# A change to a kernel

A Trainium2 kernel in raw Bass. Each change is traced through the code before it is run; then its result is given, and at the end why.

## The inputs

From the reference program:

~~~python
kernel_name = 'mk_conv_preact_d2_conv_nchw256_49dd4a'
_drawn_inputs = setup_inputs
def setup_inputs(seed: int = 0):
    np.random.seed(seed)
    _w = jnp.asarray
    def _rec_inputs():
        import jax
        import jax.numpy as jnp
        _gk = jax.random.key(seed)
        x = -0.0002023 + 1 * jax.random.normal(jax.random.fold_in(_gk, 1), (8, 256, 56, 56), jnp.float32)
        return x
    x = _rec_inputs()
    def _L0_conv_setup():
        import jax, jax.numpy as jnp
        import numpy as np
        KH, KW = (3, 3)
        PAD = 1
        STRIDE = 1
        IN_CH, OUT_CH = (256, 256)
        SPARSITY = 0.9
        key = jax.random.key(seed)
        kx, kw, km = jax.random.split(key, 3)
        x = jax.random.normal(kx, (8, IN_CH, 56, 56), dtype=jnp.float32)
        in_feats = IN_CH * KH * KW
        w_dense = jax.random.normal(kw, (OUT_CH, in_feats), dtype=jnp.float32) * 0.05
        mask = (jax.random.uniform(km, (OUT_CH, in_feats)) > SPARSITY).astype(jnp.float32)
        weight = w_dense * mask
        return {'x': x, 'weight': weight}
    _L0_conv_all = _L0_conv_setup()
    _L0_conv_in = {k: v for k, v in _L0_conv_all.items() if k in ('weight', )}
    del _L0_conv_all
    def _L1_conv_setup():
        import jax, jax.numpy as jnp
        from jax import lax
        import numpy as np
        WS = 4
        DIM = 8
        HEADS = 32
        TOT = 256
        CIN = 256
        COUT = 256
        NS = 1
        BN_EPS = 1e-05
        def _avg_pool5(x):
            s = lax.reduce_window(x, 0.0, lax.add, (1, 1, 5, 5), (1, 1, 1, 1), [(0, 0), (0, 0), (2, 2), (2, 2)])
            return s / 25.0
        key = jax.random.key(seed)
        k0, k1, k2 = jax.random.split(key, 3)
        B, H, W = (4, 192, 192)
        x = jax.random.normal(k0, (B, CIN, H, W), jnp.float32)
        qkv_w = jax.random.normal(k1, (3 * TOT, CIN), jnp.float32) * 0.02
        proj_w = jax.random.normal(k2, (COUT, TOT * (1 + NS)), jnp.float32) * 0.02
        bn_gamma = jnp.ones((COUT,), jnp.float32)
        bn_beta = jnp.zeros((COUT,), jnp.float32)
        bn_mean = jnp.zeros((COUT,), jnp.float32)
        bn_var = jnp.ones((COUT,), jnp.float32)
        return {'x': x, 'qkv_w': qkv_w, 'proj_w': proj_w, 'bn_gamma': bn_gamma, 'bn_beta': bn_beta, 'bn_mean': bn_mean, 'bn_var': bn_var}
    _L1_conv_all = _L1_conv_setup()
    _L1_conv_in = {k: v for k, v in _L1_conv_all.items() if k in ('qkv_w', 'proj_w', 'bn_gamma', 'bn_beta', 'bn_mean', 'bn_var', )}
    del _L1_conv_all
    return {
        "x": x,
        "L0_conv_weight": _L0_conv_in["weight"],
        "L1_conv_qkv_w": _L1_conv_in["qkv_w"],
        "L1_conv_proj_w": _L1_conv_in["proj_w"],
        "L1_conv_bn_gamma": _L1_conv_in["bn_gamma"],
        "L1_conv_bn_beta": _L1_conv_in["bn_beta"],
        "L1_conv_bn_mean": _L1_conv_in["bn_mean"],
        "L1_conv_bn_var": _L1_conv_in["bn_var"],
    }
def setup_inputs(seed=0):
    import zlib
    import numpy as np
    out = dict(_drawn_inputs(seed))
    spreads = {'L1_conv_bn_gamma': (1.0, 0.6),
     'L1_conv_bn_beta': (0.0, 0.1),
     'L1_conv_bn_mean': (0.0, 0.1),
     'L1_conv_bn_var': (1.0, 0.6)}
    factors = {}
    for name, (base, spread) in spreads.items():
        noise = np.random.default_rng([zlib.crc32(name.encode()), seed]).standard_normal(out[name].shape)
        drawn = base * np.exp(spread * noise) if base else spread * noise
        out[name] = jnp.asarray(drawn.astype(out[name].dtype))
    for name, factor in factors.items():
        out[name] = (out[name] * factor).astype(out[name].dtype)
    return out
~~~

## The kernel

This version passes the check below. Parts that the changes do not touch are left out, as marked.

~~~python
import numpy as np
import concourse.bass as bass
from concourse import mybir
from contextlib import ExitStack
F32 = mybir.dt.float32
F32R = mybir.dt.float32r
ALU = mybir.AluOpType
ACT = mybir.ActivationFunctionType
AXIS = mybir.AxisListType
B, C, H, W = 8, 256, 56, 56
P = 128
KT = C // P
MT = C // P
HW = H * W
TAPS = 3
PADW = W + 2
PRODUCTS = (1, 2, 0, 3)
PARTS = ((0, 0), (0, 1), (1, 0))
PAIRS = W // 2
CONV_H = 14
CONV_CHUNKS = H // CONV_H
CONV_IN = CONV_H + 2
CONV_N = CONV_H * PAIRS
CONV_D = KT * CONV_IN * PAIRS
CONV_STEPS = CONV_CHUNKS * len(PRODUCTS)
ALL_STEPS = B * CONV_STEPS
XP_STEPS = 2 * CONV_CHUNKS - 1
TAPS_K = KT * TAPS * C
WS = 4
TOK = WS * WS
WIN_PER_ROW = W // WS
ROWS = H // WS
ROW_TOK = WIN_PER_ROW * TOK
NWIN = 8
TT = NWIN * TOK
WINDOWS = ROWS * WIN_PER_ROW
TILES = -(-WINDOWS // NWIN)
CHUNKS = 7
CHUNK = HW // CHUNKS
DIM = 8
G = 2 * C // P
QUADS = P // 32
HEADS_Q = 32 // DIM
PLACES = 4
QW = HEADS_Q * (DIM + 1)
HEADS_B = G * HEADS_Q
SLOTS = NWIN + 1
GN_GROUP = C // 32
GN_EPS = 1e-5
BN_EPS = 1e-5
DEN_EPS = 1e-15
POOL_SCALE = 1.0 / 25.0
HEAD_ROWS = ROWS - 2
HEAD = HEAD_ROWS * ROW_TOK
DMA = 16
WARM_GROUP_NORM, WARM_FIRST_TILE, WARM_START = 4, 16, 22
CONSTS = 10
BANK_Q = 0
BANK_KV = 1
BANK_O = 2
BANK_A = 4
BANK_G = 2
BANK_IDLE = 3
BANK_C = ((4, 5), (6, 7))
def tile_units(t):
    return 2 if (t + 1) * NWIN <= WINDOWS else 1
def parts_of_tile(t):
    first, end = t * NWIN, min((t + 1) * NWIN, WINDOWS)
    while first < end:
        row, col = divmod(first, WIN_PER_ROW)
        n = min(end - first, WIN_PER_ROW - col)
        yield row, col, n, first - t * NWIN
        first += n
STATS_AT = {(1 + (i + 1) // 4, (i + 1) % 4): i for i in range(CHUNKS)}
LOOPED = TILES - 3
def gn0_of(img):
    return 2 * img - 1 if img else 0
def gn1_of(img):
    return 2 * img + 2 if img < B - 1 else 2 * img + 1
def build(nc, x, w_conv, w_q, w_kv, w_proj, bn, gavg, pool_m, ident, hmask, vinit, out):
    ctx = ExitStack()
    with ctx:
        def sb(name, shape, dtype=F32):
            return ctx.enter_context(nc.sbuf_tensor(name, shape, dtype))
        def sem(name):
            return ctx.enter_context(nc.semaphore(name))
# ... lines 87 to 89 left out
        wp = sb("wp", [P, QUADS, C])
# ... lines 91 to 123 left out
        ve = sb("ve", [TT, 2, PLACES, 2, C // DIM * (DIM + 1)])
        kvm = sb("kvm", [P, 2, 2, 2 * PLACES * QW])
        den = sb("den", [TT, 2, 2 * HEADS_B])
        rcp = sb("rcp", [TT, 2, 2 * HEADS_B])
        ao = sb("ao", [TT, 4 * P])
        at = sb("at", [P, QUADS, 2, TT])
        yb = sb("yb", [P, MT, TT])
        ps = ctx.enter_context(nc.psum_tensor("ps", [P, 8, 512], F32))
        xp_flat = xp[:].rearrange("p k y x -> p (k y x)")
        kvm_flat = kvm[:].rearrange("p h r c -> p (h r c)")
        wkv_raw = kvm_flat[:, 0:KT * 2 * C].rearrange("p (k o) -> p k o", k=KT)
        poolm_raw = kvm_flat[0:TT, KT * 2 * C:KT * 2 * C + TT]
        wspace = xs[:, 1].rearrange("p k n -> p (k n)")
# ... lines 137 to 142 left out
        w_loaded = sem("w_loaded")
# ... lines 144 to 157 left out
        v_ready = sem("v_ready")
        vp_ready = sem("vp_ready")
        q_ready = sem("q_ready")
        qraw_ready = sem("qraw_ready")
        at_ready = sem("at_ready")
        y_ready = sem("y_ready")
# ... lines 164 to 169 left out
        conv_added = sem("conv_added")
# ... lines 171 to 183 left out
        xh_low = sem("xh_low")
        kv_low = sem("kv_low")
        att_w_low = sem("att_w_low")
        masked = sem("masked")
        den_ready = sem("den_ready")
        rcp_ready = sem("rcp_ready")
        ao_ready = sem("ao_ready")
# ... lines 191 to 193 left out
        out_ready = sem("out_ready")
        block = ctx.enter_context(nc.Block())
        def xs_row(img, mt, row):
            return xs[:, img % 2, mt, row * ROW_TOK:(row + 1) * ROW_TOK]
        def held(eng, value):
            return value if isinstance(value, int) else eng.to_reg(value)
# ... lines 200 to 235 left out
        def _(pe):
            def keep_warm(n, bank=BANK_IDLE):
                for _ in range(n):
                    nc.tensor.matmul(ps[:, bank, :], wkv[:, 0, 0, 0:P], wkv[:, 0, 0, :], start=True, stop=True)
            def product(v, mt):
                kk = v % len(PRODUCTS)
                k = PRODUCTS[kk]
                if v < len(PRODUCTS):
                    pe.wait_ge(w_ready, kk + 1)
                pe.wait_ge(d_low, v + 1)
                pe.wait_ge(conv_added, 2 * v + mt + 1)
                n = 0
                for part_w, part_d in PARTS:
                    for kt in range(KT):
                        for dy in range(TAPS):
                            d0 = (kt * CONV_IN + dy) * PAIRS
                            last = nc.tensor.matmul(
                                ps[:, BANK_C[kk % 2][mt], 0:CONV_N],
                                wc[:, part_w, k, kt * TAPS + dy, mt * P:(mt + 1) * P],
                                dp[:, kk % 2, part_d, d0:d0 + CONV_N],
                                start=(n == 0), stop=(n == len(PARTS) * KT * TAPS - 1))
                            n += 1
                last.then_inc(conv_done, 1)
            def group_sum(n, s):
                pe.wait_ge(gn_in, 2 * n + s + 1)
                src = mv[:, :, 0] if s == 0 else dev[:, 1, :]
                nc.tensor.matmul(ps[:, BANK_G, s * KT:(s + 1) * KT], gav[:], src,
                                 start=True, stop=True).then_inc(gsum_done, 1)
            def keys_values(n, e):
                pe.wait_ge(xh_low, n)
                for i, (part_w, part_x) in enumerate(PARTS):
                    for kt in range(KT):
                        last = nc.tensor.matmul(ps[0:TT, BANK_KV, :], xt[:, part_x, e, kt, :], wkv[:, part_w, kt, :],
                                                start=(i == 0 and kt == 0), stop=(i == len(PARTS) - 1 and kt == KT - 1))
                last.then_inc(kv_done, 1)
            def q_of_tile(e):
                for mt in range(MT):
                    for kt in range(KT):
                        last = nc.tensor.matmul(ps[:, BANK_Q, mt * TT:(mt + 1) * TT],
                                                wq[:, kt, mt * P:(mt + 1) * P], xh[:, e, kt, :],
                                                start=(kt == 0), stop=(kt == KT - 1))
                last.then_inc(q_done, 1)
            def pooled(n):
                pe.wait_ge(kv_low, n)
                for part in range(2):
                    last = nc.tensor.matmul(ps[0:TT, BANK_KV, :], poolm[:], kv_part[:, part, :],
                                            start=(part == 0), stop=(part == 1))
                last.then_inc(pool_done, 1)
            def keys_times_values(h, e, units):
                for gg in range(2):
                    for r in range(units):
                        for q in range(QUADS):
                            k0 = h * C + gg * P + 32 * q
                            v0 = (gg * QUADS + q) * QW
                            last = nc.tensor.matmul(
                                ps[32 * q:32 * q + 32, BANK_A + 2 * h + r, gg * PLACES * QW:(gg + 1) * PLACES * QW],
                                kr[64 * r:64 * r + 64, e, k0:k0 + 32],
                                ve[64 * r:64 * r + 64, e, :, h, v0:v0 + QW], start=True, stop=True)
                last.then_inc(ktv_done, 1)
            def attend(e, units):
                for u in range(units):
                    for g in range(G):
                        for r in range(2):
                            for c in range(4):
                                w = 4 * u + c
                                k0 = ((g % 2) * PLACES + c) * QW
                                last = nc.tensor.matmul(
                                    ps[32 * c:32 * c + 32, BANK_O + r, (u * G + g) * QW:(u * G + g + 1) * QW],
                                    qs[64 * r:64 * r + 64, g, e, w * 32:w * 32 + 32],
                                    kvm[64 * r:64 * r + 64, g // 2, u, k0:k0 + QW],
                                    start=True, stop=True)
                last.then_inc(att_done, 1)
            def project(e, units):
                n = units * TT // 2
                for mt in range(MT):
                    for q in range(QUADS):
                        last = nc.tensor.matmul(ps[:, BANK_Q, mt * TT:mt * TT + n],
                                                wp[:, q, mt * P:(mt + 1) * P], at[:, q, e, 0:n],
                                                start=(q == 0), stop=(q == QUADS - 1))
                last.then_inc(proj_done, 1)
            def turn(units):
                for r in range(2):
                    for u in range(units):
                        last = nc.tensor.transpose(ps[:, BANK_O + r, u * P:(u + 1) * P],
                                                   ao[:, (2 * r + u) * P:(2 * r + u + 1) * P], idn[:])
                    last.then_inc(tr_done, 1)
            def tile(T, e, s=None):
                first, final = s == 0, s == TILES - 1
                units = 1 if final else 2
                n0, n1, n2, masks = held(pe, T), held(pe, T + 1), held(pe, T + 2), held(pe, T * 2 + 2)
                pe.wait_ge(w_loaded, DMA)
                pe.wait_ge(v_ready, n1)
                keys_times_values(0, e, units)
                if not first:
                    if not final:
                        pe.wait_ge(xh_low, n2)
                        pe.wait_ge(y_ready, n0)
                        q_of_tile(1 - e)
                    pe.wait_ge(ao_ready, n0)
                    turn(2)
                if not final:
                    pe.wait_ge(vp_ready, n1)
                    keys_values(n2, 1 - e)
                pe.wait_ge(w_loaded, DMA)
                pe.wait_ge(vp_ready, n1)
                keys_times_values(1, e, units)
                if not first:
                    pe.wait_ge(at_ready, n0)
                    if not final:
                        pe.wait_ge(q_ready, n2)
                    else:
                        pe.wait_ge(y_ready, n0)
                    project(1 - e, 2)
                pe.wait_ge(w_loaded, DMA)
                pe.wait_ge(masked, masks)
                pe.wait_ge(q_ready, n1)
                pe.wait_ge(qp_ready, n1)
                attend(e, units)
                if not final:
                    pooled(n2)
            def attention(b):
                t0 = b * TILES
                pe.wait_ge(xh_low, t0 + 2)
                pe.wait_ge(q_ready, t0 + 1)
                q_of_tile(1)
                if b < B - 1:
                    pe.wait_ge(conv_added, 2 * ((b + 1) * CONV_STEPS + len(PRODUCTS)) + 4)
                tile(t0, 0, 0)
                with pe.Fori(0, LOOPED // 2) as i:
                    for e in (1, 0):
                        tile(t0 + i * 2 + (2 - e), e)
                for s in range(LOOPED + 1, TILES):
                    tile(t0 + s, s % 2, s)
            def last_tile(b):
                pe.wait_ge(at_ready, (b + 1) * TILES)
                pe.wait_ge(y_ready, (b + 1) * TILES)
                project(0, 1)
            def first_tile(b):
                pe.wait_ge(xh_low, b * TILES + 1)
                pe.wait_ge(y_ready, b * TILES + 1)
                keys_values(b * TILES + 1, 0)
                q_of_tile(0)
            def later_chunks(b):
                for c in range(1, CONV_CHUNKS):
                    for kk in range(len(PRODUCTS)):
                        v = b * CONV_STEPS + c * len(PRODUCTS) + kk
                        product(v, 0)
                        if b >= 1 and (c, kk) == (1, 0):
                            pe.wait_ge(ao_ready, b * TILES)
                            turn(1)
                        if b + 1 < B and (c, kk) == (CONV_CHUNKS - 1, 1):
                            group_sum(gn0_of(b + 1), 1)
                        product(v, 1)
                        if b >= 1 and (c, kk) == (1, 0):
                            last_tile(b - 1)
                        if b + 1 < B and (c, kk) == (CONV_CHUNKS - 1, 0):
                            group_sum(gn0_of(b + 1), 0)
            def first_chunk(b):
# ... lines 394 to 398 left out
                product(v + 1, 0)
                product(v + 1, 1)
                first_tile(b)
                product(v + 2, 0)
                pooled(b * TILES + 1)
                product(v + 2, 1)
                product(v + 3, 0)
                product(v + 3, 1)
            pe.wait_ge(gav_loaded, DMA)
            for s in range(2):
                group_sum(0, s)
            for _ in range(WARM_START):
                nc.tensor.matmul(ps[:, BANK_IDLE, 0:P], gav[:], gav[:], start=True, stop=True)
            for v in range(len(PRODUCTS)):
                for mt in range(MT):
                    product(v, mt)
            pe.wait_ge(att_w_low, 1)
            pe.wait_ge(c_loaded, CONSTS * DMA)
            for b in range(B):
                later_chunks(b)
                if b + 1 < B:
                    first_chunk(b)
                else:
                    group_sum(gn1_of(b), 0)
                    keep_warm(WARM_GROUP_NORM)
                    group_sum(gn1_of(b), 1)
                    keep_warm(WARM_FIRST_TILE)
                    first_tile(b)
                    keep_warm(WARM_FIRST_TILE)
                    pooled(b * TILES + 1)
                attention(b)
            pe.wait_ge(ao_ready, B * TILES)
            turn(1)
            last_tile(B - 1)
        @block.scalar
        def _(act):
            def root(n):
                act.wait_ge(gn_var, n + 1)
                nc.scalar.activation(dev[:, 3, :], dev[:, 2, :], ACT.Sqrt).then_inc(root_ready, 1)
            def split(v):
                act.wait_ge(d_ready, v + 1)
                if v >= 2:
                    act.wait_ge(conv_done, 2 * v - 2)
                nc.scalar.copy(dp[:, v % 2, 0, :], dt[:, v % 2, :]).then_inc(d_high, 1)
            def split_tile(b, t):
                act.wait_ge(xh_ready, b * TILES + t + 1)
                if t >= 2:
                    act.wait_ge(kv_done, b * TILES + t - 1)
                nc.scalar.copy(xt[:, 0, t % 2], xh[:, t % 2]).then_inc(xh_high, 1)
            def keys_values(b, t):
                act.wait_ge(kv_done, b * TILES + t + 1)
                if t >= 1:
                    act.wait_ge(pool_done, b * TILES + t)
                nc.scalar.copy(kv_part[:, 0, :], ps[0:TT, BANK_KV, :])
                if t >= 2:
                    act.wait_ge(ktv_done, 2 * (b * TILES + t) - 3)
                nc.scalar.activation(kr[:, t % 2, 0:C], ps[0:TT, BANK_KV, 0:C], ACT.Relu)
                for e in range(PLACES):
                    last = nc.scalar.activation(
                        ve[:, t % 2, e, 0].rearrange("p (n m) -> p n m", m=DIM + 1)[:, :, 0:DIM],
                        ps[0:TT, BANK_KV, C:2 * C].rearrange("p (n m) -> p n m", m=DIM),
                        ACT.Copy, scale=vmask[:, e:e + 1])
                last.then_inc(v_ready, 1)
            def pooled_keys_values(b, t):
                act.wait_ge(pool_done, b * TILES + t + 1)
                nc.scalar.activation(kr[:, t % 2, C:2 * C], ps[0:TT, BANK_KV, 0:C], ACT.Relu, scale=POOL_SCALE)
                for e in range(PLACES):
                    last = nc.scalar.activation(
                        ve[:, t % 2, e, 1].rearrange("p (n m) -> p n m", m=DIM + 1)[:, :, 0:DIM],
                        ps[0:TT, BANK_KV, C:2 * C].rearrange("p (n m) -> p n m", m=DIM),
                        ACT.Copy, scale=vmaskp[:, e:e + 1])
                last.then_inc(vp_ready, 1)
            def q_of_tile(b, t):
                act.wait_ge(q_done, b * TILES + t + 1)
                if t >= 1:
                    act.wait_ge(qsum_ready, b * TILES + t)
                nc.scalar.copy(qraw[:], ps[:, BANK_Q, 0:MT * TT]).then_inc(qraw_ready, 1)
                if t >= 2:
                    act.wait_ge(att_done, b * TILES + t - 1)
                for a in range(2):
                    last = nc.scalar.activation(
                        qs[:, 0:MT, t % 2, :].rearrange("p m (w a t) -> p m w a t", a=2, t=TOK)[:, :, :, a, :],
                        ps[:, BANK_Q, 0:MT * TT].rearrange("p (m w t) -> p m w t", m=MT, t=TOK),
                        ACT.Relu, scale=qmask[:, a:a + 1])
                last.then_inc(q_ready, 1)
            def batch_norm(b, t):
                n = tile_units(t) * TT // 2
                act.wait_ge(proj_done, b * TILES + t + 1)
                if t >= 1:
                    act.wait_ge(out_ready, b * TILES + t)
                for mt in range(MT):
                    last = nc.scalar.activation(yb[:, mt, 0:n], ps[:, BANK_Q, mt * TT:mt * TT + n],
                                                ACT.Identity, bias=bns[:, mt:mt + 1], scale=bni[:, mt:mt + 1])
                last.then_inc(y_ready, 1)
            def turned(b, t):
                n = tile_units(t)
                for r in range(2):
                    act.wait_ge(tr_done, 2 * (b * TILES + t) + r + 1)
                    last = nc.scalar.copy(
                        at[:, 2 * r:2 * r + 2, t % 2, 0:n * 64].rearrange("p a (w t) -> p w a t", t=TOK),
                        ps[:, BANK_O + r, 0:n * P].rearrange("p (w a t) -> p w a t", a=2, t=TOK))
                last.then_inc(at_ready, 1)
            def attention(b):
                for s in range(TILES):
                    if s + 1 < TILES:
                        q_of_tile(b, s + 1)
                    if s >= 1:
                        turned(b, s - 1)
                    if s + 1 < TILES:
                        keys_values(b, s + 1)
                    if s + 2 < TILES:
                        split_tile(b, s + 2)
                    if s >= 1:
                        batch_norm(b, s - 1)
                    if s + 1 < TILES:
                        pooled_keys_values(b, s + 1)
            def later_chunks(b):
                for c in range(1, CONV_CHUNKS):
                    for kk in range(len(PRODUCTS)):
                        v = b * CONV_STEPS + c * len(PRODUCTS) + kk
                        if b >= 1 and (c, kk) == (1, 0):
                            turned(b - 1, TILES - 1)
                        if b + 1 < B and (c, kk) == (CONV_CHUNKS - 1, 1):
                            root(gn0_of(b + 1))
                        if v + 2 < ALL_STEPS:
                            split(v + 2)
                        if b >= 1 and (c, kk) == (1, 0):
                            batch_norm(b - 1, TILES - 1)
            def first_chunk(b):
# ... lines 528 to 531 left out
                split_tile(b, 1)
                split(v + 3)
                keys_values(b, 0)
                q_of_tile(b, 0)
                pooled_keys_values(b, 0)
                split(v + 4)
                split(v + 5)
            act.wait_ge(bn_step, 1)
            nc.scalar.activation(bnt[:, 1, :], bnt[:, 0, :], ACT.Sqrt).then_inc(bn_ready, 1)
            act.wait_ge(w_loaded, DMA)
            for n, k in enumerate((0, 3, 1, 2)):
                if n >= 2:
                    act.wait_ge(w_step, n + 2)
                nc.scalar.copy(wc[:, 0, k], wprod[k]).then_inc(w_high, 1)
            root(0)
            for v in range(2):
                split(v)
            act.wait_ge(c_loaded, CONSTS * DMA)
            nc.scalar.copy(wkv[:, 0], wkv_raw).then_inc(att_w_high, 1)
            nc.scalar.copy(poolm[:], poolm_raw).then_inc(y_ready, 1)
            act.wait_ge(bn_step, 9)
            for v in range(len(PRODUCTS)):
                split(v + 2)
            for b in range(B):
# ... lines 556 to 559 left out
                    root(gn1_of(b))
                    split_tile(b, 0)
                    split_tile(b, 1)
                    keys_values(b, 0)
                    q_of_tile(b, 0)
                    pooled_keys_values(b, 0)
                attention(b)
            turned(B - 1, TILES - 1)
            batch_norm(B - 1, TILES - 1)
        @block.vector
        def _(dve):
            def step(n, k, ins):
                ins.then_inc(gn_step, 1)
# ... lines 573 to 607 left out
            def xp_of_chunk(img, c):
                if img or c:
                    dve.wait_ge(d_ready, img * CONV_STEPS + c * len(PRODUCTS))
                if c == 0:
                    for col in (0, PADW - 1):
# ... lines 613 to 622 left out
            def product_inputs(v):
                if v >= ALL_STEPS:
                    return
                (img, c), kk = divmod(v // len(PRODUCTS), CONV_CHUNKS), v % len(PRODUCTS)
                if kk == 0:
                    xp_of_chunk(img, c)
                    dve.wait_ge(xp_ready, img * XP_STEPS + c * 2 + 1)
                if v >= 2:
                    dve.wait_ge(d_low, v - 1)
                d = [xp[:, :, :, j:j + W - 1:2].rearrange("p k y x -> p (k y) x") for j in range(4)]
                in0, in1, op = ((d[0], d[2], ALU.subtract), (d[1], d[2], ALU.add),
                                (d[2], d[1], ALU.subtract), (d[1], d[3], ALU.subtract))[PRODUCTS[kk]]
                nc.vector.tensor_tensor(dt[:, v % 2, :].rearrange("p (y x) -> p y x", x=PAIRS),
                                        in0, in1, op).then_inc(d_ready, 1)
            def low_parts(v):
                if v >= ALL_STEPS:
                    return
                dve.wait_ge(d_high, v + 1)
                nc.vector.tensor_tensor(dp[:, v % 2, 1, :], dt[:, v % 2, :], dp[:, v % 2, 0, :].bitcast(F32),
                                        ALU.subtract).then_inc(d_low, 1)
            def add_product(v, mt):
                (img, c), kk = divmod(v // len(PRODUCTS), CONV_CHUNKS), v % len(PRODUCTS)
                k = PRODUCTS[kk]
                dve.wait_ge(conv_done, 2 * v + mt + 1)
                if kk:
                    dve.wait_ge(conv_added, 2 * v + mt + 3)
                pair = xs[:, img % 2, mt, c * (CONV_H * W):(c + 1) * (CONV_H * W)].rearrange("p (n e) -> p n e", e=2)
                for e, op in {0: ((0, ALU.add),), 1: ((0, ALU.add), (1, ALU.add)),
                              2: ((0, ALU.add), (1, ALU.subtract)), 3: ((1, ALU.subtract),)}[k]:
                    last = nc.vector.tensor_tensor(pair[:, :, e], pair[:, :, e],
                                                   ps[:, BANK_C[kk % 2][mt], 0:CONV_N], op)
                last.then_inc(conv_added, 1)
                if kk == len(PRODUCTS) - 1:
                    dve.wait_ge(conv_added, 2 * v + mt + 5)
                    for half in range(2):
                        o = c * (CONV_H * W) + half * CONV_N
                        last = nc.vector.bn_stats(st1[:, mt, 2 * c + half, :], xs[:, img % 2, mt, o:o + CONV_N])
                    last.then_inc(st1_done, 1)
            def later_chunks(b):
                for c in range(1, CONV_CHUNKS):
                    for kk in range(len(PRODUCTS)):
                        v = b * CONV_STEPS + c * len(PRODUCTS) + kk
                        at = (c, kk) if b + 1 < B else None
                        low_parts(v + 1)
                        if at == (CONV_CHUNKS - 1, 1):
                            group_means(gn0_of(b + 1), gn0)
                        if at == (CONV_CHUNKS - 1, 2):
                            group_norm_end(gn0_of(b + 1), gn0)
                        product_inputs(v + 2)
                        if at == (CONV_CHUNKS - 1, 0):
                            dve.wait_ge(st0_done, (b + 2) * CHUNKS)
                            channel_stats(gn0_of(b + 1), st0)
                        add_product(v, 0)
                        if at == (CONV_CHUNKS - 1, 1):
                            group_variances(gn0_of(b + 1))
                        add_product(v, 1)
                        if at in STATS_AT:
                            if STATS_AT[at] == 0:
                                dve.wait_ge(x_loaded, (b + 2) * (KT * DMA))
                            if STATS_AT[at] == CHUNKS - 1:
                                dve.wait_ge(x_tail_loaded, (b + 2) * (KT * DMA))
                            stats_x(b + 1, STATS_AT[at])
            def first_chunk(b):
# ... lines 686 to 702 left out
                add_product(v + 1, 0)
                add_product(v + 1, 1)
                low_parts(v + 3)
                kv_low_part(b, 0)
                product_inputs(v + 4)
                add_product(v + 2, 0)
                pooled_q(b, 0)
                add_product(v + 2, 1)
                low_parts(v + 4)
                product_inputs(v + 5)
                add_product(v + 3, 0)
                add_product(v + 3, 1)
            def normalize_tile(b, t):
                if t >= 2:
                    dve.wait_ge(q_done, b * TILES + t - 1)
                    dve.wait_ge(xh_high, b * TILES + t - 1)
                for row, col, n, first in parts_of_tile(t):
                    for kt in range(KT):
                        last = nc.vector.tensor_scalar(
                            xh[:, t % 2, kt, first * TOK:(first + n) * TOK].rearrange("p (w r c) -> p w r c", r=WS, c=WS),
                            xs_row(b, kt, row).rearrange("p (r w c) -> p w r c", r=WS, c=WS)[:, col:col + n],
                            gn1[:, 0, kt:kt + 1], gn1[:, 1, kt:kt + 1], ALU.subtract, ALU.mult)
                last.then_inc(xh_ready, 1)
            def tile_low(b, t):
                dve.wait_ge(xh_high, b * TILES + t + 1)
                nc.vector.tensor_tensor(xt[:, 1, t % 2], xh[:, t % 2], xt[:, 0, t % 2].bitcast(F32),
                                        ALU.subtract).then_inc(xh_low, 1)
            def kv_low_part(b, t):
                dve.wait_ge(v_ready, b * TILES + t + 1)
                nc.vector.tensor_tensor(kv_part[:, 1, :], ps[0:TT, BANK_KV, :], kv_part[:, 0, :].bitcast(F32),
                                        ALU.subtract).then_inc(kv_low, 1)
            def weights(b, t):
                n = tile_units(t) * HEADS_B
                o = ps[0:TT, BANK_O:BANK_O + 2, 0:n * (DIM + 1)].rearrange("p r (h m) -> p r h m", m=DIM + 1)
                dve.wait_ge(att_done, b * TILES + t + 1)
                nc.vector.tensor_scalar(den[:, :, 0:n], o[:, :, :, DIM], DEN_EPS, None, ALU.add).then_inc(den_ready, 1)
                dve.wait_ge(den_ready, b * TILES + t + 1)
                nc.vector.reciprocal(rcp[:, :, 0:n], den[:, :, 0:n]).then_inc(rcp_ready, 1)
            def outputs(b, t):
                n = tile_units(t) * HEADS_B
                o = ps[0:TT, BANK_O:BANK_O + 2, 0:n * (DIM + 1)].rearrange("p r (h m) -> p r h m", m=DIM + 1)
                dve.wait_ge(rcp_ready, b * TILES + t + 1)
                if t >= 1:
                    dve.wait_ge(tr_done, 2 * (b * TILES + t))
                nc.vector.tensor_tensor(
                    ao[:].rearrange("p (r h m) -> p r h m", r=2, m=DIM)[:, :, 0:n, :], o[:, :, :, 0:DIM],
                    rcp[:, :, 0:n].unsqueeze(3).to_broadcast([TT, 2, n, DIM]),
                    ALU.mult).then_inc(ao_ready, 1)
            def mask(b, t, h):
                n = tile_units(t)
                dve.wait_ge(ktv_done, 2 * (b * TILES + t) + h + 1)
                nc.vector.tensor_tensor(
                    kvm[:, h, 0:n].rearrange("p r (g c) -> p r g c", g=2),
                    ps[:, BANK_A + 2 * h:BANK_A + 2 * h + n, 0:2 * PLACES * QW].rearrange("p r (g c) -> p r g c", g=2),
                    hm4[:].unsqueeze(1).unsqueeze(1).to_broadcast([P, n, 2, PLACES * QW]),
                    ALU.mult).then_inc(masked, 1)
            def pooled_q(b, t):
                dve.wait_ge(qsum_ready, b * TILES + t + 1)
                if t >= 2:
                    dve.wait_ge(att_done, b * TILES + t - 1)
                for a in range(2):
                    last = nc.vector.tensor_scalar(
                        qs[:, MT:G, t % 2, :].rearrange("p m (w a t) -> p m w a t", a=2, t=TOK)[:, :, :, a, :],
                        qsum[:].rearrange("p (m w t) -> p m w t", m=MT, t=TOK),
                        qmaskp[:, a:a + 1], 0.0, ALU.mult, ALU.max)
                last.then_inc(qp_ready, 1)
            def attention(b):
                for s in range(TILES):
                    mask(b, s, 0)
                    if s + 2 < TILES:
                        normalize_tile(b, s + 2)
                    mask(b, s, 1)
                    if s + 1 < TILES:
                        kv_low_part(b, s + 1)
                    if s + 2 < TILES:
                        tile_low(b, s + 2)
                    if s + 1 < TILES:
                        pooled_q(b, s + 1)
                    weights(b, s)
                    outputs(b, s)
            nc.vector.memset(ve[:], 0.0).then_inc(set_up, 1)
            for q in range(QUADS):
                nc.vector.memset(qmask[32 * q:32 * q + 32, q % 2:q % 2 + 1], 1.0)
                nc.vector.memset(qmask[32 * q:32 * q + 32, 1 - q % 2:2 - q % 2], 0.0)
                nc.vector.memset(qmaskp[32 * q:32 * q + 32, q % 2:q % 2 + 1], POOL_SCALE)
                last = nc.vector.memset(qmaskp[32 * q:32 * q + 32, 1 - q % 2:2 - q % 2], 0.0)
            last.then_inc(set_up, 1)
            dve.wait_ge(bn_loaded, DMA)
            nc.vector.tensor_scalar(bnt[:, 0, :], bnp[:, 3, :], BN_EPS, None, ALU.add).then_inc(bn_step, 1)
            dve.wait_ge(bn_step, 1)
            dve.wait_ge(bn_ready, 1)
# ... lines 794 to 798 left out
            dve.wait_ge(bn_step, 4)
            nc.vector.tensor_scalar(bnt[:, 5, :], bnt[:, 4, :], 0.5, None, ALU.mult).then_inc(bn_step, 1)
            dve.wait_ge(bn_step, 5)
            nc.vector.reciprocal(bnt[:, 2, :], bnt[:, 5, :]).then_inc(bn_step, 1)
# ... lines 803 to 808 left out
            for k in range(4):
                nc.vector.memset(dev[:, k, :], 0.0).then_inc(conv_added, 1)
            def w_do(n, ins):
                ins.then_inc(w_step, 1)
                dve.wait_ge(w_step, n)
            g0, gsum, g1, g2 = wprod
            dve.wait_ge(w_loaded, DMA)
            w_do(1, nc.vector.tensor_tensor(wouter, g0, g2, ALU.add))
            w_do(2, nc.vector.tensor_tensor(gsum, wouter, g1, ALU.add))
# ... lines 818 to 820 left out
            def taps_low(k):
                dve.wait_ge(w_high, len(PRODUCTS))
                nc.vector.tensor_tensor(wc[:, 1, k], wprod[k], wc[:, 0, k].bitcast(F32),
                                        ALU.subtract).then_inc(w_ready, 1)
            taps_low(PRODUCTS[0])
            dve.wait_ge(x_loaded, KT * DMA)
            for c in range(CHUNKS):
                if c == CHUNKS - 1:
                    dve.wait_ge(x_tail_loaded, KT * DMA)
                stats_x(0, c)
            dve.wait_ge(st0_done, CHUNKS)
            dve.wait_ge(conv_added, 4)
            channel_stats(0, st0)
            group_means(0, gn0)
# ... lines 835 to 842 left out
            nc.vector.tensor_tensor(wkv[:, 1], wkv_raw, wkv[:, 0].bitcast(F32), ALU.subtract).then_inc(att_w_low, 1)
            dve.wait_ge(c_loaded, CONSTS * DMA)
            dve.wait_ge(set_up, 2)
            for n in range(PLACES):
# ... lines 847 to 852 left out
            dve.wait_ge(set_up, 4)
            nc.vector.tensor_scalar(vmaskp[:], vmask[:], POOL_SCALE, None, ALU.mult).then_inc(set_up, 1)
            for par in range(2):
                for e in range(PLACES):
# ... lines 857 to 865 left out
            for b in range(B):
# ... lines 867 to 869 left out
                else:
# ... lines 871 to 874 left out
                    group_norm_end(gn1_of(b), gn1)
                    for t in range(2):
                        normalize_tile(b, t)
                    for t in range(2):
                        tile_low(b, t)
                    kv_low_part(b, 0)
                    pooled_q(b, 0)
                attention(b)
        @block.gpsimd
        def _(pool):
            def pool_q(b, t):
                n = b * TILES + t
                pool.wait_ge(qraw_ready, n + 1)
# ... lines 888 to 912 left out
            def add_tile(b, t):
                pool.wait_ge(y_ready, b * TILES + t + 2)
                for row, col, n, first in parts_of_tile(t):
                    for mt in range(MT):
                        xrow = xs_row(b, mt, row).rearrange("p (r w c) -> p w r c", r=WS, c=WS)[:, col:col + n]
                        last = nc.gpsimd.tensor_tensor(
                            xrow, yb[:, mt, first * TOK:(first + n) * TOK].rearrange("p (w r c) -> p w r c", r=WS, c=WS),
                            xrow, ALU.add)
                last.then_inc(out_ready, 1)
            for b in range(B):
                pool_q(b, 0)
                for s in range(TILES):
                    if s + 1 < TILES:
                        pool_q(b, s + 1)
                    if 1 <= s:
                        add_tile(b, s - 1)
                add_tile(b, TILES - 1)
def kernel(x, L0_conv_weight, L1_conv_qkv_w, L1_conv_proj_w, L1_conv_bn_gamma, L1_conv_bn_beta,
           L1_conv_bn_mean, L1_conv_bn_var):
    import concourse.bacc as bacc
    from concourse.bass_utils import run_bass_kernel_spmd
    def channels_first(w, split):
        return np.ascontiguousarray(w.reshape((split, P) + w.shape[1:]).swapaxes(0, 1))
# ... lines 936 to 957 left out
    args = [nc.dram_tensor(n, a.shape, F32, kind="ExternalInput").ap() for n, a in arrays.items()]
    out = nc.dram_tensor("out", (B, C, H, W), F32, kind="ExternalOutput").ap()
# ... lines 960 to 963 left out
~~~

## The check

Each version is built for the chip and then run in the instruction-level simulator with its race detector on. The run must end, and the outputs must be finite and agree with the reference within bounds. A version can fail by a data race, a semaphore race, a deadlock, NaN or inf, wrong values, a read of memory that it has not written, or a refusal by the build. The simulator fills memory that was never written with NaN and refuses most reads of bytes that still belong to an earlier tile. The race detector takes semaphore waits and drains, with what follows from them, as order. Queue order serves between TensorE's matmuls and transposes, except in the row-tile case below; on another engine it does not order a compute instruction's write after an earlier compute instruction's read, whatever the distance. It also counts as data races, when nothing orders them, two engines on one PSUM bank and 32-partition quadrant, reads included; two matmuls from different row tiles of one tiling mode into one bank and quadrant; and two Pool instructions in which different Q7 cores both read or both write the same 16 partitions, the cores being counted from each operand's start partition. A wait on an engine's compute instruction covers its earlier compute instructions. Most reads of SBUF or PSUM bytes last written under another tensor's name are refused, padding included.

## Change 1, to the kernel above

~~~diff
--- before.py
+++ after.py
@@ -53,7 +53,7 @@
 HEAD_ROWS = ROWS - 2
 HEAD = HEAD_ROWS * ROW_TOK
 DMA = 16
-WARM_GROUP_NORM, WARM_FIRST_TILE, WARM_START = 4, 16, 22
+WARM_GROUP_NORM, WARM_FIRST_TILE, WARM_TILE, WARM_START = 4, 16, 12, 22
 CONSTS = 10
 BANK_Q = 0
 BANK_KV = 1
@@ -62,6 +62,7 @@
 BANK_G = 2
 BANK_IDLE = 3
 BANK_C = ((4, 5), (6, 7))
+Y0 = 2 * PLACES * QW
 def tile_units(t):
     return 2 if (t + 1) * NWIN <= WINDOWS else 1
 def parts_of_tile(t):
@@ -72,7 +73,8 @@
         yield row, col, n, first - t * NWIN
         first += n
 STATS_AT = {(1 + (i + 1) // 4, (i + 1) % 4): i for i in range(CHUNKS)}
-LOOPED = TILES - 3
+LOOPED = TILES - 5
+FIRST_LOOPED = 2
 def gn0_of(img):
     return 2 * img - 1 if img else 0
 def gn1_of(img):
@@ -127,7 +129,7 @@
         rcp = sb("rcp", [TT, 2, 2 * HEADS_B])
         ao = sb("ao", [TT, 4 * P])
         at = sb("at", [P, QUADS, 2, TT])
-        yb = sb("yb", [P, MT, TT])
+        yb = sb("yb", [P, 2, MT, TT])
         ps = ctx.enter_context(nc.psum_tensor("ps", [P, 8, 512], F32))
         xp_flat = xp[:].rearrange("p k y x -> p (k y x)")
         kvm_flat = kvm[:].rearrange("p h r c -> p (h r c)")
@@ -305,12 +307,12 @@
                                     kvm[64 * r:64 * r + 64, g // 2, u, k0:k0 + QW],
                                     start=True, stop=True)
                 last.then_inc(att_done, 1)
-            def project(e, units):
+            def project(e, units, apart):
                 n = units * TT // 2
                 for mt in range(MT):
+                    y = ps[:, BANK_Q, mt * TT:mt * TT + n] if apart else ps[:, BANK_A + mt, Y0:Y0 + n]
                     for q in range(QUADS):
-                        last = nc.tensor.matmul(ps[:, BANK_Q, mt * TT:mt * TT + n],
-                                                wp[:, q, mt * P:(mt + 1) * P], at[:, q, e, 0:n],
+                        last = nc.tensor.matmul(y, wp[:, q, mt * P:(mt + 1) * P], at[:, q, e, 0:n],
                                                 start=(q == 0), stop=(q == QUADS - 1))
                 last.then_inc(proj_done, 1)
             def turn(units):
@@ -320,61 +322,81 @@
                                                    ao[:, (2 * r + u) * P:(2 * r + u + 1) * P], idn[:])
                     last.then_inc(tr_done, 1)
             def tile(T, e, s=None):
-                first, final = s == 0, s == TILES - 1
-                units = 1 if final else 2
-                n0, n1, n2, masks = held(pe, T), held(pe, T + 1), held(pe, T + 2), held(pe, T * 2 + 2)
-                pe.wait_ge(w_loaded, DMA)
-                pe.wait_ge(v_ready, n1)
-                keys_times_values(0, e, units)
-                if not first:
-                    if not final:
-                        pe.wait_ge(xh_low, n2)
-                        pe.wait_ge(y_ready, n0)
-                        q_of_tile(1 - e)
-                    pe.wait_ge(ao_ready, n0)
-                    turn(2)
-                if not final:
-                    pe.wait_ge(vp_ready, n1)
-                    keys_values(n2, 1 - e)
-                pe.wait_ge(w_loaded, DMA)
-                pe.wait_ge(vp_ready, n1)
-                keys_times_values(1, e, units)
-                if not first:
-                    pe.wait_ge(at_ready, n0)
-                    if not final:
-                        pe.wait_ge(q_ready, n2)
-                    else:
-                        pe.wait_ge(y_ready, n0)
-                    project(1 - e, 2)
+                def is_tile(d):
+                    return s is None or 0 <= s + d < TILES
+                def units(d):
+                    return 2 if s is None else tile_units(s + d)
+                n0, n1, n2, n3, n4 = [held(pe, T + d) for d in range(5)]
+                masks, own_mask = held(pe, T * 2 + 2), held(pe, T * 2 + 3)
                 pe.wait_ge(w_loaded, DMA)
                 pe.wait_ge(masked, masks)
                 pe.wait_ge(q_ready, n1)
                 pe.wait_ge(qp_ready, n1)
-                attend(e, units)
-                if not final:
-                    pooled(n2)
+                if is_tile(-1):
+                    pe.wait_ge(at_ready, n0)
+                attend(e, units(0))
+                if is_tile(1):
+                    pe.wait_ge(w_loaded, DMA)
+                    pe.wait_ge(v_ready, n2)
+                    if is_tile(-2):
+                        pe.wait_ge(y_ready, n0)
+                    keys_times_values(0, 1 - e, units(1))
+                    pe.wait_ge(w_loaded, DMA)
+                    pe.wait_ge(vp_ready, n2)
+                    keys_times_values(1, 1 - e, units(1))
+                if is_tile(3):
+                    pe.wait_ge(xh_low, n4)
+                    pe.wait_ge(vp_ready, n3)
+                    keys_values(n4, 1 - e)
+                if is_tile(2):
+                    pe.wait_ge(q_ready, n2)
+                    q_of_tile(e)
+                if is_tile(1):
+                    pe.wait_ge(ao_ready, n1)
+                    turn(units(0))
+                if is_tile(-1):
+                    if is_tile(1):
+                        pe.wait_ge(masked, own_mask)
+                    else:
+                        pe.wait_ge(q_ready, n1)
+                    project(1 - e, 2, not is_tile(1))
+                if is_tile(3):
+                    pooled(n4)
             def attention(b):
                 t0 = b * TILES
-                pe.wait_ge(xh_low, t0 + 2)
+                pe.wait_ge(xh_low, t0 + 3)
+                pe.wait_ge(vp_ready, t0 + 2)
+                keys_values(t0 + 3, 0)
                 pe.wait_ge(q_ready, t0 + 1)
                 q_of_tile(1)
-                if b < B - 1:
-                    pe.wait_ge(conv_added, 2 * ((b + 1) * CONV_STEPS + len(PRODUCTS)) + 4)
-                tile(t0, 0, 0)
+                pe.wait_ge(conv_added, 2 * ((b + 1) * CONV_STEPS + (len(PRODUCTS) if b + 1 < B else 0)) + 4)
+                pe.wait_ge(w_loaded, DMA)
+                pe.wait_ge(v_ready, t0 + 1)
+                keys_times_values(0, 0, 2)
+                pe.wait_ge(w_loaded, DMA)
+                pe.wait_ge(vp_ready, t0 + 1)
+                keys_times_values(1, 0, 2)
+                pooled(t0 + 3)
+                for s in range(FIRST_LOOPED):
+                    tile(t0 + s, s % 2, s)
                 with pe.Fori(0, LOOPED // 2) as i:
-                    for e in (1, 0):
-                        tile(t0 + i * 2 + (2 - e), e)
-                for s in range(LOOPED + 1, TILES):
+                    for e in range(2):
+                        tile(t0 + FIRST_LOOPED + i * 2 + e, e)
+                for s in range(FIRST_LOOPED + LOOPED, TILES):
                     tile(t0 + s, s % 2, s)
             def last_tile(b):
                 pe.wait_ge(at_ready, (b + 1) * TILES)
                 pe.wait_ge(y_ready, (b + 1) * TILES)
-                project(0, 1)
+                project(0, 1, True)
             def first_tile(b):
                 pe.wait_ge(xh_low, b * TILES + 1)
+                keys_values(b * TILES + 1, 0)
                 pe.wait_ge(y_ready, b * TILES + 1)
-                keys_values(b * TILES + 1, 0)
                 q_of_tile(0)
+            def second_tile(b):
+                pe.wait_ge(xh_low, b * TILES + 2)
+                pe.wait_ge(vp_ready, b * TILES + 1)
+                keys_values(b * TILES + 2, 1)
             def later_chunks(b):
                 for c in range(1, CONV_CHUNKS):
                     for kk in range(len(PRODUCTS)):
@@ -402,7 +424,9 @@
                 product(v + 2, 0)
                 pooled(b * TILES + 1)
                 product(v + 2, 1)
+                second_tile(b)
                 product(v + 3, 0)
+                pooled(b * TILES + 2)
                 product(v + 3, 1)
             pe.wait_ge(gav_loaded, DMA)
             for s in range(2):
@@ -424,8 +448,11 @@
                     group_sum(gn1_of(b), 1)
                     keep_warm(WARM_FIRST_TILE)
                     first_tile(b)
-                    keep_warm(WARM_FIRST_TILE)
+                    keep_warm(WARM_TILE)
                     pooled(b * TILES + 1)
+                    second_tile(b)
+                    keep_warm(WARM_TILE)
+                    pooled(b * TILES + 2)
                 attention(b)
             pe.wait_ge(ao_ready, B * TILES)
             turn(1)
@@ -484,10 +511,11 @@
             def batch_norm(b, t):
                 n = tile_units(t) * TT // 2
                 act.wait_ge(proj_done, b * TILES + t + 1)
-                if t >= 1:
-                    act.wait_ge(out_ready, b * TILES + t)
+                if t >= 2 or b and t == 0:
+                    act.wait_ge(out_ready, b * TILES + t - min(t, 1))
                 for mt in range(MT):
-                    last = nc.scalar.activation(yb[:, mt, 0:n], ps[:, BANK_Q, mt * TT:mt * TT + n],
+                    y = ps[:, BANK_Q, mt * TT:mt * TT + n] if t >= TILES - 2 else ps[:, BANK_A + mt, Y0:Y0 + n]
+                    last = nc.scalar.activation(yb[:, t % 2, mt, 0:n], y,
                                                 ACT.Identity, bias=bns[:, mt:mt + 1], scale=bni[:, mt:mt + 1])
                 last.then_inc(y_ready, 1)
             def turned(b, t):
@@ -499,19 +527,19 @@
                         ps[:, BANK_O + r, 0:n * P].rearrange("p (w a t) -> p w a t", a=2, t=TOK))
                 last.then_inc(at_ready, 1)
             def attention(b):
-                for s in range(TILES):
-                    if s + 1 < TILES:
-                        q_of_tile(b, s + 1)
-                    if s >= 1:
-                        turned(b, s - 1)
-                    if s + 1 < TILES:
-                        keys_values(b, s + 1)
-                    if s + 2 < TILES:
-                        split_tile(b, s + 2)
+                for s in range(-1, TILES):
+                    if s + 3 < TILES:
+                        keys_values(b, s + 3)
+                    if 0 <= s < TILES - 1:
+                        turned(b, s)
                     if s >= 1:
                         batch_norm(b, s - 1)
-                    if s + 1 < TILES:
-                        pooled_keys_values(b, s + 1)
+                    if s + 4 < TILES:
+                        split_tile(b, s + 4)
+                    if s + 3 < TILES:
+                        pooled_keys_values(b, s + 3)
+                    if s + 2 < TILES:
+                        q_of_tile(b, s + 2)
             def later_chunks(b):
                 for c in range(1, CONV_CHUNKS):
                     for kk in range(len(PRODUCTS)):
@@ -535,6 +563,9 @@
                 q_of_tile(b, 0)
                 pooled_keys_values(b, 0)
                 split(v + 4)
+                split_tile(b, 2)
+                keys_values(b, 1)
+                pooled_keys_values(b, 1)
                 split(v + 5)
             act.wait_ge(bn_step, 1)
             nc.scalar.activation(bnt[:, 1, :], bnt[:, 0, :], ACT.Sqrt).then_inc(bn_ready, 1)
@@ -563,6 +594,9 @@
                     keys_values(b, 0)
                     q_of_tile(b, 0)
                     pooled_keys_values(b, 0)
+                    split_tile(b, 2)
+                    keys_values(b, 1)
+                    pooled_keys_values(b, 1)
                 attention(b)
             turned(B - 1, TILES - 1)
             batch_norm(B - 1, TILES - 1)
@@ -706,9 +740,11 @@
                 kv_low_part(b, 0)
                 product_inputs(v + 4)
                 add_product(v + 2, 0)
-                pooled_q(b, 0)
+                normalize_tile(b, 2)
                 add_product(v + 2, 1)
+                tile_low(b, 2)
                 low_parts(v + 4)
+                kv_low_part(b, 1)
                 product_inputs(v + 5)
                 add_product(v + 3, 0)
                 add_product(v + 3, 1)
@@ -767,19 +803,21 @@
                         qmaskp[:, a:a + 1], 0.0, ALU.mult, ALU.max)
                 last.then_inc(qp_ready, 1)
             def attention(b):
-                for s in range(TILES):
-                    mask(b, s, 0)
-                    if s + 2 < TILES:
-                        normalize_tile(b, s + 2)
-                    mask(b, s, 1)
+                for s in range(-1, TILES):
+                    if s >= 0:
+                        weights(b, s)
+                        outputs(b, s)
                     if s + 1 < TILES:
-                        kv_low_part(b, s + 1)
-                    if s + 2 < TILES:
-                        tile_low(b, s + 2)
+                        mask(b, s + 1, 0)
+                        mask(b, s + 1, 1)
+                    if s + 4 < TILES:
+                        normalize_tile(b, s + 4)
                     if s + 1 < TILES:
                         pooled_q(b, s + 1)
-                    weights(b, s)
-                    outputs(b, s)
+                    if s + 3 < TILES:
+                        kv_low_part(b, s + 3)
+                    if s + 4 < TILES:
+                        tile_low(b, s + 4)
             nc.vector.memset(ve[:], 0.0).then_inc(set_up, 1)
             for q in range(QUADS):
                 nc.vector.memset(qmask[32 * q:32 * q + 32, q % 2:q % 2 + 1], 1.0)
@@ -878,7 +916,9 @@
                     for t in range(2):
                         tile_low(b, t)
                     kv_low_part(b, 0)
-                    pooled_q(b, 0)
+                    normalize_tile(b, 2)
+                    tile_low(b, 2)
+                    kv_low_part(b, 1)
                 attention(b)
         @block.gpsimd
         def _(pool):
@@ -916,14 +956,14 @@
                     for mt in range(MT):
                         xrow = xs_row(b, mt, row).rearrange("p (r w c) -> p w r c", r=WS, c=WS)[:, col:col + n]
                         last = nc.gpsimd.tensor_tensor(
-                            xrow, yb[:, mt, first * TOK:(first + n) * TOK].rearrange("p (w r c) -> p w r c", r=WS, c=WS),
+                            xrow, yb[:, t % 2, mt, first * TOK:(first + n) * TOK].rearrange("p (w r c) -> p w r c", r=WS, c=WS),
                             xrow, ALU.add)
                 last.then_inc(out_ready, 1)
             for b in range(B):
                 pool_q(b, 0)
-                for s in range(TILES):
-                    if s + 1 < TILES:
-                        pool_q(b, s + 1)
+                for s in range(-1, TILES):
+                    if s + 2 < TILES:
+                        pool_q(b, s + 2)
                     if 1 <= s:
                         add_tile(b, s - 1)
                 add_tile(b, TILES - 1)
~~~

### Trace

1. The hunks in order:
 - Constants: `WARM_TILE`, `Y0 = 2 * PLACES * QW` = 288, `LOOPED` = 20, `FIRST_LOOPED` = 2 (TILES = 25).
 - `yb` gains a parity dimension.
 - `project` takes `apart`: it writes bank 0, or banks 4/5 at columns 288 to 415.
 - PE `tile` is reordered: attend(s), ktv(s+1), kv(s+3), q(s+2), turn(s), project(s-1), pooled(s+3).
 - PE `attention` gets a new prologue. `first_tile` is reordered, `second_tile` is new, and both are called in `first_chunk` and the last-image path.
 - ScalarE: `batch_norm` gets new source banks and a new `out_ready` wait. `attention` now runs from s = -1. The prologue handles tiles 1 and 2.
 - VectorE: `attention` is reordered; the prologue gains normalize/low of tile 2 and `kv_low_part(b, 1)`.
 - GpSimd: `yb` parity, and `pool_q` runs one tile further ahead.

2. Shapes. Each ktv output uses columns 0 to 287 (gg 0 and 1, 144 each). Y starts at 288 and n = 128 ends at 416, inside 512. `at[:, q, e, 0:n]` is 128 wide. For the last tile n is 64. `yb` grows by 1 KiB per partition; the full space sum cannot be formed from the printed lines. Loop tiles are 2..21, then 22, 23, 24; parity e = s % 2 holds because FIRST_LOOPED is even.

3. Do `project` and `batch_norm` choose the same bank? `project(1 - e, 2, not is_tile(1))` in tile s handles t = s-1 and is apart only for s = 24, so t = 23. `last_tile` (t = 24) is apart. `batch_norm` uses bank 0 for `t >= TILES - 2`, which is 23 and 24. They agree, and t = 22 goes to banks 4/5.

4. Accumulation in banks 4/5: the four matmuls of each project chain run together, and ktv groups are single matmuls. A `start` there clears bits but no unfinished sum, as the Trainium skill's PSUM page describes zero regions. Values stay intact.

5. Steady state of bank 4, tile s. ktv(s+1, 0) waits `masked` ≥ 2T+2 (both masks of s) and `y_ready` ≥ T. With the extra initial increment from the `poolm` copy, that is batch norms 0..s-2 of this image. The project of s-2 went out in tile s-1, so its reader has finished. project(s-1) waits `masked` ≥ 2T+3, so mask(s+1, 0) has read banks 4/5. Both directions are closed for a middle trip such as s = 10: y_ready t0+10 means batch_norm(8) is done.

6. Does anything circle? For s = 10, VectorE does weights(10) after attend(10), and mask(11) after ktv(11). ScalarE kv(13) needs kv_done 14, pool_done 13 and ktv(11, 0), all issued by PE before turn(10). turned(10) needs turn(10), which needs outputs(10). batch_norm(9) needs project(9), which needs mask(11, 0). normalize(14) needs q_done 13, that is q(12), which PE issues in tile 10 before project. PE's pooled(13) needs kv_low(13), whose v_ready comes from kv(13). No cycle.

7. Prologue: PE `second_tile` waits xh_low t0+2 and vp_ready t0+1. ScalarE's `keys_values(b, 2)` at s = -1 waits ktv_done 2·t0+1, given by `keys_times_values(0, 0, 2)`, which PE issues without needing kv(2) evacuated. `normalize_tile(b, 2)` waits q_done t0+1, from `first_tile`. Part of first_chunk is left out, notably its first lines; the printed part shows no cycle.

8. Other buffers. kvm: mask(s+1) follows weights(s), which waits att_done of s. `at` parity: turned(s) follows tr_done, and PE order puts project(s-2) before that turn. `yb`: batch_norm(t) for t ≥ 2 waits out_ready b·25+t-1, so add_tile(t-2) is done; t = 0 with b > 0 waits all 25 of the previous image; t = 1 is covered through that earlier wait. `kr`: `2 * (...) - 3` guarantees ktv(t-2, 0) before columns 0..C are rewritten. All closed.

9. Last trips, banks 4/5. Tile 23 runs project(22) into `ps[:, BANK_A + mt, Y0:Y0 + n]`, banks 4 and 5. ScalarE reads it in `batch_norm(b, 22)` at s = 23, after `turned(b, 23)`. What orders the next write of bank 4 after that read? Tile 24 has `is_tile(1)` false, so `pe.wait_ge(y_ready, n0)` is skipped together with ktv. The remaining waits of tile 24 are:
 - `masked` 2T+2
 - `q_ready` n1
 - `qp_ready` n1
 - `at_ready` n0 = t0+24
 - `q_ready` n1 again before project(23)
 
 The removed block's final branch had `pe.wait_ge(y_ready, n0)` before `project`; the new one has `q_ready` only.

10. Does `at_ready` cover it? at_ready t0+24 is the increment of turned(23). In ScalarE's loop the order is `turned(b, s)` and then `batch_norm(b, s - 1)`, so batch_norm(22) comes after that increment. A wait covers earlier instructions, not this later one. q_ready t0+25 comes from q_of_tile(24) at s = 22, earlier still.

11. Can another engine carry the order? VectorE's mask(24) waits ktv_done; its ScalarE-side waits (v_ready, xh_high) end with kv_low_part(24) at s = 21 and tile_low at s = 20. pooled_q(24) rests on pool_q(24), which GpSimd issues at s = 22 before add_tile(21); earlier add_tiles reach only batch norms through 20. None of them knows batch_norm(22).

12. The next write: for b < 7, `later_chunks(b + 1)` begins with `product(v, 0)` at c = 1, kk = 0, v = 16(b+1)+4. Its bank is `BANK_C[0][0]` = 4, columns 0 to 391, overlapping Y at 288 to 415. Its waits are d_low v+1 and conv_added 2v+1. conv_added 2v+4 was already waited at the head of attention. d_low v+1 is `low_parts(v+4)` in the printed first-chunk tail; VectorE's first low part after attention is already the next product's. Neither comes after batch_norm(22). `ao_ready`, `turn(1)` and `last_tile`'s `y_ready` wait all follow `product(v, 0)`.

13. Consequence: TensorE's write to bank 4, all four quadrants, is unordered with ScalarE's read of the same bank and the same columns. project(23) between them is PE work and gives no order across engines. The Trainium skill's PSUM page says two engines on one bank and quadrant at once is a collision. In this check the unordered pair is a race even if timing happens to separate it.

14. Ranking: nothing found deadlocks, refuses or reads unwritten bytes. The gap of steps 9 to 12 stands at every image boundary, first between images 0 and 1, on every schedule as far as ordering goes. Forecast: the race detector reports bank 4 between batch_norm of tile 22 and the next image's first later-chunk product.

Verdict before the run: it fails with a data race (chance of passing: 6 in 100).

### Result

The version failed with a data race.

~~~text
PsumBankConflict: PSUM bank conflict (core 0): PE WRITE(ps) and the earlier Activation READ(ps) both use PSUM bank 4, partitions 0-31, and nothing orders them: the earlier instruction is Activation instruction #500 and engine PE is only synchronized with Activation instructions through #499.
Prior Instruction I-14086 : ACT Activation wait:S[out_ready]>=21 out=[dt.float32@yb_set:[[512, 128], [1, 128]]] in=[dt.float32@ps_set+2336:[[4096, 128], [1, 128]], dt.float32@bns_set:[[2, 128], [1, 1]], dt.float32@bni_set:[[2, 128], [1, 1]], 0] func=ActivationFunctionType.Identity 
Current Instruction I-2225 :  PE Matmult wait:S[conv_added]>=41 out=[dt.float32@ps_set+2048:[[4096, 128], [1, 392]]] in=[dt.float32r@dp_set:[[3584, 128], [1, 392]], dt.float32r@wc_set+1536:[[12288, 128], [1, 128]]] start_tensor_calc=True stop_tensor_calc=False tile_size=(128, 128) tile_position=(0, 0) 
~~~

## Trying a fix

Steps 9 to 12 found this fault: the read at `ps_set+2336` with `out_ready` 21 is `batch_norm(0, 22)` at column 288 of bank 4, and the matmul at `ps_set+2048` with `conv_added` 41 is `product(20, 0)`. TensorE needs `y_ready` t0+24 before it.

~~~diff
--- before.py
+++ after.py
@@ -360,4 +360,5 @@
                     else:
                         pe.wait_ge(q_ready, n1)
+                        pe.wait_ge(y_ready, n0)
                     project(1 - e, 2, not is_tile(1))
                 if is_tile(3):
~~~

With the increment from `poolm`, `y_ready` at t0+24 counts batch norms 0 to 22, so both bank 4 and bank 5 are released before the next image. No circle arises: `batch_norm(b, 22)` needs only `project` from tile 23, `turned(b, 23)` and `out_ready` b·25+21, all independent of tile 24's project. The remaining risk is a second fault after the first image boundary, in left-out lines; the printed guards there hold, so passing is likely. Chance of passing: 86 in 100.

The patched version passed the check.

The run confirms that the added wait closes the reported race and adds no deadlock in the simulator; the patched version was not run on a chip. The patch cures the fault: `batch_norm(b, 22)` is finished before either bank is rewritten. It gives up the overlap of `project` for tile 23 with that batch norm, though that projection writes bank 0, and in the last image no convolution follows. A wait for the same count just before `product(v, 0)` would order the same pair and keep that overlap; it was not run.

## Why change 1 failed

A read by another engine must be ordered, by a wait or a chain of waits, before the same PSUM bank and quadrant is written again, and a wait covers only the instructions up to the counted increment. The change moved most `project` outputs from `BANK_Q` into banks shared with `BANK_C`, yet dropped the last branch's wait. Before it, `project` wrote only `BANK_Q`, and the final branch waited `y_ready`.

By the skill's PSUM page the hardware neither arbitrates nor stalls, and a collision spoils reads, so a run on a chip could give wrong values and end with an error status; whether the two overlap in time there is not known, since neither version was run on a chip.

The trace in hindsight. Steps 9, 10 and 12 decided it: tile 24 skips the wait, `at_ready` comes too early, and no other wait on `y_ready` stands between that tile and `product(v, 0)`.

One step is false. Step 9: "The remaining waits of tile 24 are" lists five; `pe.wait_ge(w_loaded, DMA)` also runs, so there are six. It gives no order after `batch_norm(22)`.

Step 7 said that part of `first_chunk` is left out; step 11 also leaned on `pool_q`, whose body is partly left out. The result settles that neither supplied the missing order. The patched version, which differs by one wait, shows no deadlock in the reordered prologue.

To carry over. When a result moves into PSUM banks that another phase also uses, check the last loop trip, where conditional blocks drop out: some wait that covers the final reader, directly or through another engine, must precede the next phase's first write to the same bank and quadrant.
